# A change to a kernel

A Trainium2 kernel in raw Bass. Each change is traced through the code before it is run; then its result is given, and at the end why.

## The inputs

From the reference program:

~~~python
kernel_name = 'mk_xattn_ffn_d2_seqx_r4_4dfbb6'
~~~

The reference program's inputs, by name, type and shape:

~~~text
x: float32 [4, 512, 512]
ctx_2048: float32 [4, 512, 512]
L0_xattn_Wi: float32 [1536, 16]
L0_xattn_bi: float32 [16]
L0_xattn_Wf: float32 [1536, 16]
L0_xattn_bf: float32 [16]
L0_xattn_ln_scale: float32 [512]
L0_ffn_router_w: float32 [16, 512]
L0_ffn_e_bias: float32 [16]
L0_ffn_gate_up_proj: float32 [16, 384, 512]
L0_ffn_down_proj: float32 [16, 512, 192]
L0_ffn_shared_gate_w: float32 [192, 512]
L0_ffn_shared_up_w: float32 [192, 512]
L0_ffn_shared_down_w: float32 [512, 192]
L1_ffn_w_gate: float32 [2048, 512]
L1_ffn_w_up: float32 [2048, 512]
L1_ffn_w_down: float32 [512, 2048]
~~~

## The kernel

This version passes the check below. Parts that the changes do not touch are left out, as marked.

~~~python
from contextlib import ExitStack, contextmanager
from itertools import chain
import concourse.bass as bass
from concourse import mybir
F32 = mybir.dt.float32
F32R = mybir.dt.float32r
BF16 = mybir.dt.bfloat16
I32 = mybir.dt.int32
U32 = mybir.dt.uint32
ALU = mybir.AluOpType
ACT = mybir.ActivationFunctionType
AX = mybir.AxisListType
P = 128
B, S, E = 4, 512, 512
NT = B * S // P
CPB = S // P
# ... lines 17 to 21 left out
QSCALE = float(DH) ** -0.5
EPS_LN, EPS_H = 1e-5, 1e-6
NEG = -1e30
NE, TOPK, FI = 16, 4, 192
FH = FI // 2
MT = 256
SHARED_T = B * S // MT
ROUTED_T = (TOPK * B * S + NE * (MT - 1)) // MT
ETILES = SHARED_T + ROUTED_T
HALVES = 2 * ETILES
SHARED_ROWS = SHARED_T * MT
ROWS = ETILES * MT
ZROWS = (ROWS - SHARED_ROWS) // NT
ZP = ZROWS // 8
assert ZP * 8 * NT == ROWS - SHARED_ROWS and ZP <= P
HID = 2048
BLK = 256
NBLK = HID // BLK
# ... lines 40 to 46 stand in the diff
        self.eng, self.sem, self.base, self.n = eng, sem, 0, 0
    def __call__(self, ins):
        ins.then_inc(self.sem, 1)
        self.n += 1
        self.eng.wait_ge(self.sem, self.base + self.n)
    def tell(self, ins):
        ins.then_inc(self.sem, 1)
        self.n += 1
    def before(self, k):
        self.eng.wait_ge(self.sem, self.base + self.n - k)
# ... lines 57 to 64 left out
def done(n, credit=2):
    return n + 1 + credit
class Arena:
    def __init__(self, nc, at):
        self.nc, self.at = nc, at
# ... lines 70 to 77 left out
def build(nc, x, ctx, ctxT, Wi, bi, Wf, bf, ln_scale, router_wT, e_bias, gate_upT, downT,
          w_gateT, w_upT, w_downT, out, stop=99):
    with ExitStack() as stack:
        def sem(name):
            return stack.enter_context(nc.semaphore(name))
        base = (nc.sbuf_base + 63) // 64 * 64
        keep = Arena(nc, base)
        X = keep("X", [P, NT, E])
        ident = keep("ident", [P, P])
        stats = keep("stats", [P, NT, 6])
        mv = keep("mv", [P, NT, 2])
        std = keep("std", [P, NT])
        rstd = keep("rstd", [P, NT])
        gain = keep("gain", [P, NT, NH])
        statsx = keep("statsx", [P, CPB, 6])
        mvx = keep("mvx", [P, CPB, 2])
        stdx = keep("stdx", [P, CPB])
        rstdx = keep("rstdx", [P, CPB])
        eps = keep("eps", [P, 2])
        slot = keep("slot", [P, NT, TOPK], U32)
        ck = keep("ck", [P, NT, TOPK])
        etab = keep("etab", [1, ETILES + 1], I32)
        pA, pB, pC, pD = [stack.enter_context(nc.psum_tensor(f"p{n}", [P, 2, 512], F32)) for n in "ABCD"]
        M_dram = nc.dram_tensor("M_dram", (P, S), F32, kind="Internal").ap()
        Xs = nc.dram_tensor("Xs", (ROWS, E), F32, kind="Internal").ap()
        Ys = nc.dram_tensor("Ys", (ROWS, E), F32, kind="Internal").ap()
        a1 = Arena(nc, keep.at)
        qT = a1("qT", [P, NT, KC, P])
        tk = a1("tk", [P, 4, CPB, P])
        decB = a1("decB", [P, CPB, P])
        lnb = a1("lnb", [P, E])
# ... lines 109 to 111 left out
        zero = a1("zero", [P, E])
        wg = a1("wg", [P, 3 * KC, 64])
        gb = a1("gb", [64, 1])
        a1a = Arena(nc, a1.at)
# ... lines 116 to 151 left out
        xn2 = a2("xn2", [P, NT, E])
# ... lines 153 to 155 left out
        sc = a2("sc", [P, NT, NE])
# ... lines 157 to 181 left out
        texc = a2("texc", [P, NE])
        rowb = a2("rowb", [P, NE])
# ... lines 184 to 188 left out
        dn_raw = a3("dn_raw", [FH, 2, 2, E])
        gu_hi = a3("gu_hi", [P, 2, KC, 2 * FI], F32R)
        gu_lo = a3("gu_lo", [P, 2, KC, 2 * FI], F32R)
        dn_hi = a3("dn_hi", [FH, 2, 2, E], F32R)
        dn_lo = a3("dn_lo", [FH, 2, 2, E], F32R)
        xr = a3("xr", [P, 2, 2, E])
        x_hi = a3("x_hi", [P, 2, KC, P], F32R)
        x_lo = a3("x_lo", [P, 2, KC, P], F32R)
        sg = a3("sg", [P, 2, FI])
        hh = a3("hh", [P, 2, FI])
        h_hi = a3("h_hi", [FH, 2, 2, P], F32R)
# ... lines 200 to 206 stand in the diff
        v_hi = a4("v_hi", [P, KC, S], F32R)
        v_lo = a4("v_lo", [P, KC, S], F32R)
        qf = a4("qf", [P, CPB, E])
        q_hi = a4("q_hi", [P, CPB, E], F32R)
        q_lo = a4("q_lo", [P, CPB, E], F32R)
        sf = a4("sf", [P, KC, E])
        s_hi = a4("s_hi", [P, KC, E], F32R)
        s_lo = a4("s_lo", [P, KC, E], F32R)
        a5 = Arena(nc, keep.at)
        w_raw, w_hi, w_lo = [], [], []
        for p in range(2):
# ... lines 218 to 224 stand in the diff
        fsg = a5("fsg", [P, 2, 512])
        fh = a5("fh", [P, 2, 512])
        fh_hi = a5("fh_hi", [P, 2, HCB, 512], F32R)
        fh_lo = a5("fh_lo", [P, 2, HCB, 512], F32R)
# ... lines 229 to 242 left out
        arg_ready, C_ready, h1_read, stm_ready = sem("arg_ready"), sem("C_ready"), sem("h1_read"), sem("stm_ready")
        hc_ready, sq_used, var_ready = sem("hc_ready"), sem("sq_used"), sem("var_ready")
        qs_ready, v1_ready, D_ready, sq_ready, hl_ready, std_h_ready = [sem(n) for n in ("qs_ready", "v1_ready", "D_ready", "sq_ready", "hl_ready", "std_h_ready")]
        qe_ready, kw_ready, arg_masked, St_ready, St_decayed = [sem(n) for n in ("qe_ready", "kw_ready", "arg_masked", "St_ready", "St_decayed")]
        xn2_ready, rout_loaded = sem("xn2_ready"), sem("rout_loaded")
        sc_done, sc_ready, sel_ready, pos_done = sem("sc_done"), sem("sc_ready"), sem("sel_ready"), sem("pos_done")
        slots_ready, xs_written, etab_ready, shared_stored = [sem(n) for n in ("slots_ready", "xs_written", "etab_ready", "shared_stored")]
        ew_loaded = [sem(f"ew_loaded{p}") for p in range(2)]
        xr_loaded = [sem(f"xr_loaded{p}") for p in range(2)]
# ... lines 252 to 261 stand in the diff
        s_done, s_sig, s_hi_x, s_lo_x, o_done, o_added = [sem(n) for n in ("s_done", "s_sig", "s_hi_x", "s_lo_x", "o_done", "o_added")]
        xn4_ready, fT_done, f_hi_ready, f_lo_ready = [sem(n) for n in ("xn4_ready", "fT_done", "f_hi_ready", "f_lo_ready")]
        fw_loaded = [sem(f"fw_loaded{p}") for p in range(2)]
        fw_hi, fw_lo = sem("fw_hi"), sem("fw_lo")
        fgu, fsg_ready, fh_ready, fh_hi_ready, fh_lo_ready, fdn, fadd, next_stats = [
            sem(n) for n in ("fgu", "fsg_ready", "fh_ready", "fh_hi_ready", "fh_lo_ready", "fdn", "fadd", "next_stats")]
# ... lines 268 to 270 left out
        def stage_end(eng, k):
            eng.drain().then_inc(stage_done[k], 1)
            eng.wait_ge(stage_done[k], ENGINES)
# ... lines 274 to 277 left out
        def flat(ap):
            return ap.rearrange("p a b -> p (a b)")
# ... lines 280 to 283 left out
        def mlstm_tiles(loop):
            with loop(B - 1) as i:
                for k in range(1, CPB + 1):
                    yield i, k, True
            for k in range(1, CPB):
                yield B - 1, k, False
        def where(i, k):
            return CPB * i + k, i + k // CPB, k % CPB, k % 2, 48 * (2 * i + k // 2 + 1)
        E_LOOPS = (HALVES - 2) // 4 - 1
        S_LOOPS = 2 * SHARED_T // 4 - 1
        KEPT = 2 * S_LOOPS - 1
        def shared_steps(eng):
# ... lines 296 to 310 stand in the diff
        def batch_steps(loop):
            with loop(B - 1) as b:
                yield b, True
            yield B - 1, False
        UNITS = NBLK * B
        F_LOOPS = (UNITS - B) // 8
        def ffn_first():
            for k in range(1, B):
                yield 0, k, True
        def ffn_steps(eng):
            with eng.Fori(0, F_LOOPS) as i:
# ... lines 322 to 329 left out
        def _(sp):
            def store_X():
                for b in range(B):
                    sp.dma_start(out[b].rearrange("(i p) f -> p i f", p=P), X[:, CPB * b:CPB * (b + 1), :]).then_inc(out_written, 16)
                sp.wait_ge(out_written, 16 * B)
            for q in range(2):
                sp.sem_inc(ys_written[q], 16)
            for b in range(B):
                sp.dma_start(X[:, CPB * b:CPB * (b + 1), :],
                             x[b].rearrange("(i p) f -> p i f", p=P)).then_inc(x_loaded[b], 16)
                if b == 0:
# ... lines 341 to 346 left out
                    sp.dma_start(lnb[:, :], ln_scale.rearrange("(o f) -> o f", o=1).to_broadcast([P, E])).then_inc(small_loaded, 16)
# ... lines 348 to 350 left out
            sp.wait_ge(aM_ready, 1)
            sp.dma_start(M_dram, Mq[:, :]).then_inc(M_stored, 16)
            sp.wait_ge(M_stored, 16)
            stage_end(sp, 0)
            with sp.Fori(0, B) as b:
                for c in range(CPB):
                    p, t = c % 2, CPB * b + c
                    zrow = sp.snap(t * ZROWS + SHARED_ROWS)
                    sp.wait_ge(qk_done, done(NG * (t - 2) + 3, QK))
                    sp.dma_start(kT[:, p], ctxT[bass.ds(b, 1), :, c * P:(c + 1) * P].rearrange("o (k p) s -> p (o k) s", p=P)).then_inc(tile_loaded[p], 16)
                    sp.dma_start(cx[:, p], ctx[bass.ds(b, 1), c * P:(c + 1) * P, :].rearrange("o p f -> p (o f)")).then_inc(tile_loaded[p], 16)
                    sp.dma_start(Mb[:, p], M_dram[bass.ds(b * 32, NH), c * P:(c + 1) * P].unsqueeze(0).to_broadcast([P, NH, P])).then_inc(tile_loaded[p], 16)
                    sp.dma_start(Xs[bass.ds(zrow, ZROWS), :].rearrange("(r p) f -> p r f", p=ZP),
                                 zero[0:ZP, :].unsqueeze(1).to_broadcast([ZP, 8, E])).then_inc(zero_filled, 16)
            sp.wait_ge(zero_filled, 16 * NT)
            stage_end(sp, 1)
            sp.dma_start(rw[:, :, :], router_wT.rearrange("(k p) e -> p k e", p=P)).then_inc(rout_loaded, 16)
            sp.dma_start(eb[:, :], e_bias.rearrange("(o f) -> o f", o=1).to_broadcast([P, NE])).then_inc(rout_loaded, 16)
            def load_rows(i, m):
                p, n = m % 2, 2 * i + m
                if not isinstance(i, int):
                    n = sp.snap(n)
                row, turned = n * MT, done(2 * n - 3, 3)
                sp.wait_ge(xT_e, turned)
                sp.sem_inc(sp_note, 1)
                sp.dma_start(xr[:, p], Xs[bass.ds(row, MT), :].rearrange("(q p) f -> p q f", p=P)).then_inc(xr_loaded[p], 16)
            def load_weights(i, m, e=None):
                p, n = m % 2, 2 * i + m
                if not isinstance(i, int):
                    n = sp.snap(n)
                for s in (gw_hi, gw_lo, dw_hi, dw_lo):
                    sp.wait_ge(s, done(n - 2))
                sp.sem_inc(sp_note, 1)
                if e is None:
                    e = sp.value_load(etab[0:1, bass.ds(n, 1)], min_val=0, max_val=NE)
                sp.dma_start(gu_raw[:, p], gate_upT[bass.ds(e, 1)].rearrange("o p k f -> p (o k) f")).then_inc(ew_loaded[p], 16)
                sp.dma_start(dn_raw[:, p], downT[bass.ds(e, 1)].rearrange("o p j f -> p (o j) f")).then_inc(ew_loaded[p], 16)
            def store_half(i, k):
                u, q = 4 * i + k, k % 2
                sp.wait_ge(y_e, done(u))
                sp.dma_start(Ys[bass.ds(u * P, P), :], yo[:, q]).then_inc(ys_written[q], 16)
            load_weights(0, 0, e=0)
            load_weights(0, 1, e=0)
            sp.wait_ge(xn2_ready, NT)
            sp.dma_start(Xs[0:SHARED_ROWS, :].rearrange("(t p) f -> p t f", p=P), xn2[:, :, :]).then_inc(shared_stored, 16)
            sp.wait_ge(shared_stored, 16)
            for m in range(3):
# ... lines 398 to 416 stand in the diff
                    load_weights(i, k // 2 + 2)
# ... lines 418 to 441 stand in the diff
                blk = 2 * i + p
                sp.wait_ge(fw_hi, done(blk - 2))
                sp.wait_ge(fw_lo, done(blk - 2))
# ... lines 445 to 450 stand in the diff
                store_X()
                return
            load_block(0, 1)
            with sp.Fori(1, NBLK // 2) as i:
                for p in range(2):
                    load_block(i, p)
            for g in range(B):
                sp.wait_ge(fadd, done(4 * (UNITS - B + g) + 3, 4))
                sp.dma_start(out[g].rearrange("(i p) f -> p i f", p=P), X[:, CPB * g:CPB * (g + 1), :]).then_inc(out_written, 16)
            sp.wait_ge(out_written, 16 * B)
        @block.gpsimd
        def _(pool):
            for s in (hl_ready, kw_ready, arg_masked, St_ready, gw_lo, dw_lo, fw_lo, fh_lo_ready):
                pool.sem_inc(s, 2)
            steps = Steps(pool, pool_step)
            steps(pool.memset(wg[:, :, :], 0.0))
            pool.sem_inc(wg_zeroed, 1)
# ... lines 468 to 485 left out
            pool.sem_inc(consts_ready, 1)
            stage_end(pool, 0)
            steps(pool.memset(v1[:, :, :, :], 1.0))
            pool.sem_inc(consts_ready, 1)
            masked = pool.to_reg(NEG)
            def weighted_k(i, k):
                t, b, c, p, loads = where(i, k)
                if c < CPB - 1:
                    pool.wait_ge(tile_loaded[p], loads)
                    pool.wait_ge(qk_done, done(NG * (t - 2) + 3, QK))
                    pool.tensor_tensor(kw[:, p], heads(cx[:, p]), bc(tk[:, 1, c, bass.ds(b * 32, NH)], [P, NH, DH]),
                                       ALU.mult).then_inc(kw_ready, 1)
            def mask(i, k):
                t, b, c, p, loads = where(i, k)
                pool.wait_ge(arg_ready, done(t))
                pool.sem_inc(pool_note, 1)
                pool.affine_select(out=Dm[:, p], in_=Dm[:, p], compare_op=ALU.is_ge, fill=masked,
                                   base=0, pattern=[[0, NH], [1, P]], channel_multiplier=-1).then_inc(arg_masked, 1)
            def state(i, k):
                t, b, c, p, loads = where(i, k)
                if c < CPB - 1:
                    if c > 0:
                        pool.wait_ge(inter_done, done(3 * b + c - 1))
                        pool.tensor_tensor(St[:, :, :], St[:, :, :], bc(decB[:, c, bass.ds(b * 32, NH)], [P, NH, V1]),
                                           ALU.mult).then_inc(St_decayed, 1)
                        pool.wait_ge(St_decayed, 3 * b + c + 1)
                    pool.wait_ge(stm_ready, done(3 * b + c))
                    if c == 0:
                        pool.sem_inc(St_decayed, 1)
                        pool.sem_inc(St_ready, 1)
                    else:
                        pool.tensor_tensor(St[:, :, :], St[:, :, :], stm[:, :, :], ALU.add).then_inc(St_ready, 1)
            def scaled(i, k):
                t = CPB * i + k
                pool.wait_ge(sq_ready, done(t))
                pool.sem_inc(pool_note, 1)
                hc = heads_of(t)
                pool.tensor_tensor(hc, hc, heads(lnb[:, :]), ALU.mult).then_inc(hl_ready, 1)
# ... lines 524 to 537 left out
            for g in range(1, B):
# ... lines 539 to 541 left out
                pool.tensor_tensor(flat(X[:, gs, :]), flat(X[:, gs, :]), qT[:, gs].rearrange("p c k n -> p (c k n)"), ALU.add).then_inc(mixed, 1)
# ... lines 543 to 553 left out
            pool.sem_inc(consts_ready, 1)
            def gu_split(i, m):
                p, n = m % 2, 2 * i + m
                pool.wait_ge(gw_hi, done(n))
                pool.tensor_tensor(gu_lo[:, p], gu_raw[:, p], gu_hi[:, p].bitcast(F32), ALU.subtract).then_inc(gw_lo, 1)
            def dn_split(i, m):
                p, n = m % 2, 2 * i + m
                pool.wait_ge(dw_hi, done(n))
                pool.tensor_tensor(dn_lo[:, p], dn_raw[:, p], dn_hi[:, p].bitcast(F32), ALU.subtract).then_inc(dw_lo, 1)
            for m in range(2):
                gu_split(0, m)
                dn_split(0, m)
            for s in (gw_lo, dw_lo):
                pool.wait_ge(s, done(1))
                pool.sem_inc(s, KEPT)
            pool.wait_ge(slots_ready, 1)
            for t in range(NT):
                for k in range(TOPK):
# ... lines 572 to 578 stand in the diff
                    gu_split(i, (k + 2) // 2)
            stage_end(pool, 3)
            def gather(b, tiles):
                for i in tiles:
                    t = CPB * b + i
                    if b >= 1:
                        pool.wait_ge(g_used, t - CPB + 1)
                    for k in range(TOPK):
                        pool.indirect_dma_start(out=G[:, i, k, :], out_offset=None, in_=Ys,
                                                in_offset=bass.IndirectOffsetOnAxis(ap=slot[:, t, k:k + 1], axis=0)).then_inc(g_loaded[i], 16)
            gather(0, range(CPB))
            for b in range(B):
                pool.wait_ge(k_hi_x, b + 1)
                pool.tensor_tensor(k_lo[:, :, :], cr[:, 0], k_hi[:, :, :].bitcast(F32), ALU.subtract).then_inc(k_lo_x, 1)
# ... lines 593 to 608 left out
            h_split(0, 0)
            for i, k, looped in chain(ffn_first(), ffn_steps(pool)):
                h_split(i, k)
                if k % 4 == 2 and (looped or 2 * i + (k + 2) // 4 < NBLK):
# ... lines 613 to 619 stand in the diff
            def std_of(tiles):
                return act.activation(std[:, tiles], mv[:, tiles, 1], ACT.Sqrt, bias=eps[:, 0:1])
            act.wait_ge(consts_ready, 1)
            for b in range(B):
# ... lines 624 to 647 left out
            def spread_q(i, k):
# ... lines 649 to 653 left out
                ins.then_inc(qe_ready, 1)
                if c > 0:
                    act.activation(qs[:, p], qt, ACT.Copy, scale=QSCALE).then_inc(qs_ready, 1)
            def values(i, k):
# ... lines 658 to 660 left out
                act.activation(v1[:, p, :, 0:DH], heads(cx[:, p]), ACT.Copy).then_inc(v1_ready, 1)
            def decays(i, k):
                t, b, c, p, loads = where(i, k)
                act.wait_ge(arg_masked, done(t))
                act.activation(Dm[:, p], Dm[:, p], ACT.Exp).then_inc(D_ready, 1)
            def squares(i, k):
                t = CPB * i + k
                act.wait_ge(hc_ready, done(t))
                act.wait_ge(sq_used, done(t - 1))
                act.sem_inc(act_note, 1)
                act.activation(sq[:, :, :], heads_of(t), ACT.Square).then_inc(sq_ready, 1)
# ... lines 672 to 685 left out
            act.activation(flat(gain[:, :, :]), flat(vsum[:, :, :]), ACT.Sqrt).then_inc(std_h_ready, 1)
            stage_end(act, 1)
            for t in range(NT):
# ... lines 689 to 692 left out
                if t >= 2:
                    act.wait_ge(sc_done, t - 1)
                act.activation(flat(xT2[:, t % 2]), pA[:, t % 2], ACT.Copy).then_inc(xT_kept, 1)
            def gu_split(i, m):
                p, n = m % 2, 2 * i + m
                act.wait_ge(ew_loaded[p], weights_loaded(i, m))
                act.wait_ge(gu_e, done(2 * n - 3, 3))
                act.activation(gu_hi[:, p], gu_raw[:, p], ACT.Copy).then_inc(gw_hi, 1)
            def dn_split(i, m):
                p, n = m % 2, 2 * i + m
                act.wait_ge(ew_loaded[p], weights_loaded(i, m))
                act.wait_ge(dn_e, done(2 * n - 3, 3))
                act.activation(dn_hi[:, p], dn_raw[:, p], ACT.Copy).then_inc(dw_hi, 1)
            def x_split(i, k):
# ... lines 707 to 709 left out
                act.activation(flat(x_hi[:, q]), pA[:, q], ACT.Copy).then_inc(x_hi_e, 1)
            def silu(i, k):
                u, q = 4 * i + k, k % 2
                act.wait_ge(gu_e, done(u, 3))
                act.wait_ge(hh_e, done(u - 2))
                act.activation(sg[:, q], pB[:, q, 0:FI], ACT.Silu).then_inc(sg_e, 1)
            def h_split(i, k):
                u, q = 4 * i + k, k % 2
                act.wait_ge(hT_e, done(u))
                act.wait_ge(dn_e, done(u - 2, 3))
                act.activation(flat(h_hi[:, q]), pC[0:FH, q, 0:2 * P], ACT.Copy).then_inc(h_hi_e, 1)
# ... lines 721 to 737 stand in the diff
            for s in (gw_hi, dw_hi):
                act.wait_ge(s, done(1))
                act.sem_inc(s, KEPT)
            x_split(0, 0)
# ... lines 742 to 757 stand in the diff
            def k_split(b):
                act.wait_ge(k_loaded, 16 * (b + 1))
                act.activation(k_hi[:, :, :], cr[:, 0], ACT.Copy).then_inc(k_hi_x, 1)
            def v_split(b):
# ... lines 762 to 772 left out
            for b, more in batch_steps(lambda n: act.Fori(0, n)):
                for n in range(KC):
                    act.wait_ge(s_done, KC * b + n + 1)
                    act.activation(sf[:, n], pA[:, n % 2], ACT.Sigmoid, scale=XSCALE).then_inc(s_sig, 1)
# ... lines 777 to 799 left out
            def gated(i, k):
                v = 8 * i + k
                for j in range(HCB):
                    act.wait_ge(fgu, done(HCB * v + j))
                    act.wait_ge(fh_ready, done(HCB * v + j - 2))
                    act.activation(fsg[:, j], pA[:, j], ACT.Silu).then_inc(fsg_ready, 1)
                for j in range(HCB):
                    act.wait_ge(fh_ready, done(HCB * v + j))
# ... lines 808 to 812 left out
            for i, k, looped in ffn_first():
# ... lines 814 to 817 left out
                    w_split(0, 1)
            for i, k, looped in ffn_steps(act):
                gated(i, k)
                if k % 4 == 2 and (looped or 2 * i + (k + 2) // 4 < NBLK):
# ... lines 822 to 828 stand in the diff
            def gates_keep(b):
                dve.wait_ge(gates_done, b + 1)
                dve.tensor_scalar(IG[32 * b:32 * b + NH, :], pC[0:NH, b % 2], gb[0:NH, 0:1], None, ALU.add)
                dve.tensor_scalar(FG[32 * b:32 * b + NH, :], pC[32:32 + NH, b % 2], gb[32:32 + NH, 0:1], None, ALU.add).then_inc(gates_kept, 1)
# ... lines 833 to 845 left out
            dve.tensor_tensor(wg[:, KC:2 * KC, :], wg[:, KC:2 * KC, :], wg[:, 2 * KC:, :], ALU.add).then_inc(wg_ready, 1)
# ... lines 847 to 867 left out
            dve.tensor_tensor_scan(Mq[:, :], onesf[:, :], Aq[:, :], -3e38, ALU.mult, ALU.max).then_inc(aM_ready, 1)
# ... lines 869 to 872 left out
            dve.tensor_scalar(mneg[:, :], Mq[:, P - 1:S:P], -1.0, None, ALU.mult).then_inc(aM_ready, 1)
# ... lines 874 to 879 left out
            def exponents(i, k):
                t, b, c, p, loads = where(i, k)
                dve.wait_ge(tile_loaded[p], loads)
                dve.tensor_tensor(Dm[:, p], bc(tk[:, 3, c, bass.ds(b * 32, NH)], [P, NH, P]), Mb[:, p], ALU.subtract).then_inc(arg_ready, 1)
            def weights(i, k, groups):
                t, b, c, p, loads = where(i, k)
                dve.wait_ge(D_ready, done(t))
                dve.wait_ge(intra_done, done(t - 2))
                for j in groups:
                    dve.wait_ge(qk_done, done(NG * t + j, QK))
                    dve.tensor_tensor(Cm[:, p, HPG * j:HPG * (j + 1), :], Dm[:, p, HPG * j:HPG * (j + 1), :],
                                      pA[:, j % 2].rearrange("p (i s) -> p i s", i=HPG), ALU.mult).then_inc(C_ready, 1)
            def state_part(i, k):
                t, b, c, p, loads = where(i, k)
                if c < CPB - 1:
# ... lines 895 to 900 left out
                    dve.tensor_tensor(part[:, :, :].rearrange("p (j h) e -> p j (h e)", j=2), pD[:, :, 0:8 * V1],
                                      mask264[:, :, :].rearrange("p h e -> p (h e)").unsqueeze(1).to_broadcast([P, 2, 8 * V1]),
                                      ALU.mult).then_inc(stm_ready, 1)
# ... lines 904 to 906 left out
            def gather_heads(i, k):
# ... lines 908 to 910 left out
                if c == 0:
                    dve.tensor_copy(H1, OUT).then_inc(h1_read, 1)
                else:
# ... lines 914 to 916 left out
                    dve.tensor_tensor(H1, H1, OUT, ALU.add).then_inc(h1_read, 1)
# ... lines 918 to 924 left out
            def variance(i, k):
                t = CPB * i + k
                dve.wait_ge(sq_ready, done(t))
                dve.tensor_reduce(vsum[:, bass.ds(t, 1), :].rearrange("p o h -> p (o h)"), sq[:, :, :], AX.X, ALU.add).then_inc(sq_used, 1)
# ... lines 929 to 944 left out
            dve.wait_ge(sq_used, done(NT - 1))
# ... lines 946 to 954 left out
            dve.tensor_scalar(vs, vs, EPS_H, None, ALU.add).then_inc(var_ready, 1)
# ... lines 956 to 959 left out
            def gained(g):
                gs = slice(CPB * g, CPB * (g + 1))
                hy = qT[:, gs].rearrange("p c k n -> p c (k n)").rearrange("p c (h d) -> p c h d", h=NH)
                dve.tensor_tensor(hy, hy, bc(gain[:, gs, :], [P, CPB, NH, DH]), ALU.mult).then_inc(scaled_heads, 1)
# ... lines 964 to 971 left out
            def norm_r(g):
# ... lines 973 to 976 left out
                for t in range(CPB * g, CPB * (g + 1)):
                    normed(xn2[:, t, :], t).then_inc(xn2_ready, 1)
            gained(0)
            dve.wait_ge(scaled_heads, 1)
            dve.tensor_tensor(flat(X[:, 0:CPB, :]), flat(X[:, 0:CPB, :]), qT[:, 0:CPB].rearrange("p c k n -> p (c k n)"), ALU.add).then_inc(mixed, 1)
# ... lines 982 to 991 left out
            dve.wait_ge(sc_ready, 1)
# ... lines 993 to 1004 left out
            dve.tensor_tensor(selb[:, :, :], pr[:, :, :], eq[:, :, :], ALU.add).then_inc(sel_ready, 1)
            steps(dve.tensor_tensor(pr4[:, :, :, :], oh[:, :, :, :], sc[:, :, :].unsqueeze(1).to_broadcast([P, TOPK, NT, NE]), ALU.mult))
            steps(dve.tensor_reduce(ckr[:, :, :], pr4[:, :, :, :], AX.X, ALU.add))
            steps(dve.tensor_reduce(csum[:, :], ckr[:, :, :].rearrange("p k t -> p t k"), AX.X, ALU.add))
            steps(dve.tensor_scalar(csum[:, :], csum[:, :], 1e-20, None, ALU.add))
            steps(dve.reciprocal(crec[:, :], csum[:, :]))
            dve.tensor_tensor(ck[:, :, :], ckr[:, :, :].rearrange("p k t -> p t k"), bc(crec[:, :], [P, NT, TOPK]), ALU.mult)
            dve.wait_ge(pos_done, 1)
            steps(dve.tensor_copy(cnt[:, :, :], pC[:, 1, 256:512].rearrange("p (t e) -> p e t", e=NE)))
            steps(dve.tensor_tensor_scan(flat(incl[:, :, :]), flat(d0[:, :, :]), flat(cnt[:, :, :]), 0.0, ALU.mult, ALU.add))
            steps(dve.tensor_tensor(excl[:, :, :], incl[:, :, :], cnt[:, :, :], ALU.subtract))
            steps(dve.tensor_tensor(nt8[:, :, :], bc(incl[:, :, NT - 1], [P, NE, 8]), iota256[:, :].unsqueeze(1).to_broadcast([P, NE, 8]), ALU.is_gt))
            steps(dve.tensor_reduce(nte[:, :], nt8[:, :, :], AX.X, ALU.add))
            steps(dve.tensor_tensor_scan(tinc[:, :], ton[:, :], nte[:, :], 0.0, ALU.mult, ALU.add))
            steps(dve.tensor_tensor(texc[:, :], tinc[:, :], nte[:, :], ALU.subtract))
            steps(dve.tensor_scalar(rowb[:, :], texc[:, :], float(MT), float(SHARED_ROWS), ALU.mult, ALU.add))
            steps(dve.tensor_tensor(excl[:, :, :], excl[:, :, :], bc(rowb[:, :], [P, NE, NT]), ALU.add))
            steps(dve.tensor_tensor(full[:, :, :], pC[:, 1, 0:256].rearrange("p (t e) -> p t e", e=NE), excl[:, :, :].rearrange("p e t -> p t e"), ALU.add))
            steps(dve.tensor_tensor(pr4[:, :, :, :], oh[:, :, :, :], full[:, :, :].unsqueeze(1).to_broadcast([P, TOPK, NT, NE]), ALU.mult))
            steps(dve.tensor_reduce(slf[:, :, :], pr4[:, :, :, :], AX.X, ALU.add))
            dve.tensor_copy(slot[:, :, :], slf[:, :, :].rearrange("p k t -> p t k")).then_inc(slots_ready, 1)
            steps(dve.tensor_scalar(texc[:, :], texc[:, :], float(SHARED_T), None, ALU.add))
            steps(dve.tensor_tensor(ecmp[:, :, :], bc(iotan[:, :], [1, ETILES + 1, NE]),
                                    texc[0:1, :].unsqueeze(1).to_broadcast([1, ETILES + 1, NE]), ALU.is_ge))
            steps(dve.tensor_reduce(ecf[:, :], ecmp[:, :, :], AX.X, ALU.add))
            dve.tensor_copy(etab[:, :], ecf[:, :]).then_inc(etab_ready, 1)
            def x_split(i, k):
                u, q = 4 * i + k, k % 2
                dve.wait_ge(x_hi_e, done(u))
                dve.tensor_tensor(flat(x_lo[:, q]), pA[:, q], flat(x_hi[:, q]).bitcast(F32), ALU.subtract).then_inc(x_lo_e, 1)
            def gate(i, k):
                u, q = 4 * i + k, k % 2
                dve.wait_ge(sg_e, done(u))
                dve.wait_ge(hT_e, done(u - 2))
                dve.tensor_tensor(hh[:, q], sg[:, q], pB[:, q, FI:2 * FI], ALU.mult).then_inc(hh_e, 1)
            def h_split(i, k):
                u, q = 4 * i + k, k % 2
                dve.wait_ge(h_hi_e, done(u))
                dve.tensor_tensor(flat(h_lo[:, q]), pC[0:FH, q, 0:2 * P], flat(h_hi[:, q]).bitcast(F32), ALU.subtract).then_inc(h_lo_e, 1)
# ... lines 1044 to 1068 stand in the diff
                            steps.tell(ins)
                        else:
                            ins.then_inc(g_used, 1)
            def measure(b):
                dve.wait_ge(g_used, CPB * (b + 1))
                dve.sem_inc(dve_note, 1)
                for i in range(CPB):
                    ins = dve.bn_stats(statsx[:, i, :], token_rows(CPB * b + i))
                steps(ins)
                dve.sem_inc(dve_note, 1)
# ... lines 1079 to 1086 left out
            def norm_tiles(b, tiles):
                for i in tiles:
                    dve.tensor_scalar(qf[:, i, :], token_rows(CPB * b + i), mvx[:, i, 0:1], rstdx[:, i:i + 1],
                                      ALU.subtract, ALU.mult).then_inc(qf_ready, 1)
# ... lines 1091 to 1100 left out
            def add_x(b, tiles):
                for i in tiles:
                    dve.wait_ge(o_done, done(CPB * b + i))
                    dve.tensor_tensor(token_rows(CPB * b + i), token_rows(CPB * b + i), pB[:, i % 2], ALU.add).then_inc(o_added, 1)
            def stats_next(b, tiles):
                dve.wait_ge(o_added, done(CPB * b + tiles[-1]))
                dve.sem_inc(dve_note, 1)
                for i in tiles:
                    dve.bn_stats(stats[:, bass.ds(CPB * b + i, 1), :].rearrange("p o f -> p (o f)"), token_rows(CPB * b + i)).then_inc(next_stats, 1)
# ... lines 1110 to 1146 left out
            def gate_f(i, k):
                for j in range(HCB):
# ... lines 1149 to 1151 left out
                    dve.tensor_tensor(fh[:, j], fsg[:, j], pB[:, j], ALU.mult).then_inc(fh_ready, 1)
            def add_f(i, k):
                v = 8 * i + k
                for tt in range(CPB):
                    t = CPB * (k % 4) + tt
                    dve.wait_ge(fdn, done(4 * v + tt, 20))
                    dve.tensor_tensor(X[:, t, :], X[:, t, :], (pC, pD)[tt // 2][:, tt % 2], ALU.add).then_inc(fadd, 1)
# ... lines 1159 to 1175 left out
        def _(pe):
# ... lines 1177 to 1216 left out
            pe.matmul(pC[:, 0], onesf[:, 0:P], flat(DG[:, :, :]), start=True, stop=True).then_inc(tok_done, 1)
            stage_end(pe, 0)
            def products(i, k):
                t, b, c, p, loads = where(i, k)
                pe.wait_ge(tile_loaded[p], loads)
                pe.wait_ge(qe_ready, done(t))
                for j in range(NG):
                    pe.wait_ge(C_ready, done(NG * t + j - 2))
                    pe.matmul(pA[:, j % 2], kT[:, p, j], flat(qe[:, p, j]), start=True, stop=True).then_inc(qk_done, 1)
                    if j == 1:
                        state_products(i, k)
                for h in range(NH):
                    if h % HPG == 0:
                        pe.wait_ge(C_ready, done(NG * t + h // HPG))
                    ins = pe.matmul(pB[:, h // 8, h % 8 * V1:(h % 8 + 1) * V1], Cm[:, p, h, :], v1[:, p, h, :], start=True, stop=True)
                ins.then_inc(intra_done, 1)
            def state_products(i, k):
                t, b, c, p, loads = where(i, k)
                pe.wait_ge(h1_read, done(t - 1))
                w = HPG * V1
                if c > 0:
                    pe.wait_ge(qs_ready, done(3 * b + c - 1))
# ... lines 1239 to 1243 left out
                pe.wait_ge(v1_ready, done(t))
                if c < CPB - 1:
                    pe.wait_ge(kw_ready, done(3 * b + c))
                    pe.wait_ge(stm_ready, done(3 * b + c - 1))
# ... lines 1248 to 1255 left out
            def scores(t):
# ... lines 1257 to 1259 left out
                ins.then_inc(sc_done, 1)
# ... lines 1261 to 1275 left out
            pe.matmul(pC[:, 1, 256:512], onesb[:, :], flat(selb[:, :, :]), start=True, stop=True).then_inc(pos_done, 1)
            def x_turn(i, k):
                u, q, wp = 4 * i + k, k % 2, k // 2 % 2
                pe.wait_ge(xr_loaded[wp], 16 * (i + k // 4 + 1))
                pe.wait_ge(x_lo_e, done(u - 2))
# ... lines 1281 to 1283 left out
            def gate_up(i, k):
                u, q, wp, n = 4 * i + k, k % 2, k // 2 % 2, 2 * i + k // 2
                pe.wait_ge(x_lo_e, done(u))
                pe.wait_ge(gw_lo, done(n))
                pe.wait_ge(hh_e, done(u - 2))
                product3(pB[:, q, 0:2 * FI], [((x_hi[:, q, c], x_lo[:, q, c]), (gu_hi[:, wp, c], gu_lo[:, wp, c])) for c in range(KC)]).then_inc(gu_e, 1)
            def h_turn(i, k):
                u, q = 4 * i + k, k % 2
                pe.wait_ge(hh_e, done(u))
                pe.wait_ge(h_lo_e, done(u - 2))
# ... lines 1294 to 1316 stand in the diff
                for n in range(KC):
                    pe.wait_ge(s_sig, done(KC * b + n - 2))
                    cols = slice(n * P, (n + 1) * P)
                    product3(pA[:, n % 2], [((q_hi[:, i, cols], q_lo[:, i, cols]), (k_hi[:, i], k_lo[:, i])) for i in range(CPB)],
                             [(q_lo_x, CPB * b + i + 1) for i in range(CPB)] if n == 0 else ()).then_inc(s_done, 1)
                pe.wait_ge(v_lo_x, b + 1)
                for i in range(CPB):
                    pe.wait_ge(o_added, done(CPB * b + i - 2))
                    rows = slice(i * P, (i + 1) * P)
                    product3(pB[:, i % 2], [((v_hi[:, n, rows], v_lo[:, n, rows]), (s_hi[:, n], s_lo[:, n])) for n in range(KC)],
# ... lines 1327 to 1341 left out
            def gate_up_f(i, k):
                v, wp, tok = 8 * i + k, k // 4 % 2, slice(k % 4 * 512, (k % 4 + 1) * 512)
                pe.wait_ge(fw_lo, done(2 * i + k // 4))
                for j in range(HCB):
                    pe.wait_ge(fh_ready, done(HCB * v + j - 2))
# ... lines 1347 to 1389 left out
def layout(inputs):
# ... lines 1391 to 1393 left out
    down = np.concatenate([g["L0_ffn_shared_down_w"][None], g["L0_ffn_down_proj"]])
# ... lines 1395 to 1406 left out
~~~

## The check

Each version is built for the chip and then run in the instruction-level simulator with its race detector on. The run must end, and the outputs must be finite and agree with the reference within bounds. A version can fail by a data race, a semaphore race, a deadlock, NaN or inf, wrong values, a read of memory that it has not written, or a refusal by the build. The simulator fills memory that was never written with NaN and refuses most reads of bytes that still belong to an earlier tile. The race detector takes semaphore waits and drains, with what follows from them, as order. Queue order serves between TensorE's matmuls and transposes, except in the row-tile case below; on another engine it does not order a compute instruction's write after an earlier compute instruction's read, whatever the distance. It also counts as data races, when nothing orders them, two engines on one PSUM bank and 32-partition quadrant, reads included; two matmuls from different row tiles of one tiling mode into one bank and quadrant; and two Pool instructions in which different Q7 cores both read or both write the same 16 partitions, the cores being counted from each operand's start partition. A wait on an engine's compute instruction covers its earlier compute instructions. Most reads of SBUF or PSUM bytes last written under another tensor's name are refused, padding included.

## Change 1, to the kernel above

~~~diff
--- before.py
+++ after.py
@@ -40,7 +40,7 @@
 HCB = BLK // P
 XSCALE = float(S) ** -0.5
 QK = 6
-X_STEPS = 18
+X_STEPS = 14
 MLSTM_STEPS = 11
 class Steps:
     def __init__(self, eng, sem):
@@ -200,7 +200,7 @@
         h_lo = a3("h_lo", [FH, 2, 2, P], F32R)
         yo = a3("yo", [P, 2, E])
         a4 = Arena(nc, keep.at)
-        G = a4("G", [P, CPB, TOPK + 1, E])
+        G = a4("G", [P, CPB, TOPK, E])
         cr = a4("cr", [P, 2, CPB, E])
         k_hi = a4("k_hi", [P, CPB, E], F32R)
         k_lo = a4("k_lo", [P, CPB, E], F32R)
@@ -218,7 +218,7 @@
             w_raw.append(a5(f"w_raw{p}", [P, 3, KC * BLK]))
             w_hi.append(a5(f"w_hi{p}", [P, 3, KC * BLK], F32R))
             w_lo.append(a5(f"w_lo{p}", [P, 3, KC * BLK], F32R))
-            assert p or a5.at <= keep.at + CPB * (TOPK + 1) * E * 4
+            assert p or a5.at <= keep.at + 4 * (CPB * TOPK * E + CPB * E)
         f_hi = a5("f_hi", [P, KC, NT * P], F32R)
         f_lo = a5("f_lo", [P, KC, NT * P], F32R)
         xn4 = a5("xn4", [P, CPB, E])
@@ -252,10 +252,9 @@
         gw_hi, gw_lo, dw_hi, dw_lo = sem("gw_hi"), sem("gw_lo"), sem("dw_hi"), sem("dw_lo")
         xT_e, x_hi_e, x_lo_e = sem("xT_e"), sem("x_hi_e"), sem("x_lo_e")
         gu_e, sg_e, hh_e = sem("gu_e"), sem("sg_e"), sem("hh_e")
-        hT_e, h_hi_e, h_lo_e, dn_e, y_e = sem("hT_e"), sem("h_hi_e"), sem("h_lo_e"), sem("dn_e"), sem("y_e")
+        hT_e, h_hi_e, h_lo_e, dn_e, y_e, y_added = [sem(n) for n in ("hT_e", "h_hi_e", "h_lo_e", "dn_e", "y_e", "y_added")]
         ys_written = [sem(f"ys_written{q}") for q in range(2)]
         g_loaded = [sem(f"g_loaded{i}") for i in range(CPB)]
-        gs_loaded = [sem(f"gs_loaded{i}") for i in range(CPB)]
         g_used, k_loaded, v_loaded = sem("g_used"), sem("k_loaded"), sem("v_loaded")
         k_hi_x, k_lo_x, v_hi_x, v_lo_x = [sem(n) for n in ("k_hi_x", "k_lo_x", "v_hi_x", "v_lo_x")]
         mvx_ready, stdx_ready, qf_ready, q_hi_x, q_lo_x = [sem(n) for n in ("mvx_ready", "stdx_ready", "qf_ready", "q_hi_x", "q_lo_x")]
@@ -296,15 +295,15 @@
             with eng.Fori(0, S_LOOPS) as i:
                 for k in range(1, 5):
                     yield i, k, True
+        def border_steps():
+            for k in range(1, 5):
+                yield S_LOOPS, k, True
         def routed_steps(eng):
-            with eng.Fori(S_LOOPS, E_LOOPS) as i:
+            with eng.Fori(S_LOOPS + 1, E_LOOPS) as i:
                 for k in range(1, 5):
                     yield i, k, True
             for k in range(1, HALVES - 4 * E_LOOPS):
                 yield E_LOOPS, k, False
-        def both_steps(eng):
-            yield from shared_steps(eng)
-            yield from routed_steps(eng)
         def weights_loaded(i, m):
             skipped = 0 if isinstance(i, int) and 2 * i + m < 2 else S_LOOPS - m % 2
             return 32 * (i + m // 2 + 1 - skipped)
@@ -398,19 +397,16 @@
                 load_rows(0, m)
             load_weights(S_LOOPS, 1, e=0)
             with sp.Fori(0, S_LOOPS - 1) as i:
-                for k in range(1, 5):
-                    if k % 2 == 0:
-                        load_rows(i, k // 2 + 2)
-                    store_half(i, k - 1)
-            for k in range(1, 5):
-                if k == 2:
-                    load_rows(S_LOOPS - 1, 3)
-                if k == 4:
-                    sp.wait_ge(etab_ready, 1)
-                    load_weights(S_LOOPS - 1, 4)
-                    sp.wait_ge(xs_written, 16 * NT * TOPK)
-                    load_rows(S_LOOPS - 1, 4)
-                store_half(S_LOOPS - 1, k - 1)
+                for m in (3, 4):
+                    load_rows(i, m)
+            load_rows(S_LOOPS - 1, 3)
+            sp.wait_ge(etab_ready, 1)
+            load_weights(S_LOOPS - 1, 4)
+            sp.wait_ge(xs_written, 16 * NT * TOPK)
+            load_rows(S_LOOPS - 1, 4)
+            for m in (3, 4):
+                load_rows(S_LOOPS, m)
+                load_weights(S_LOOPS, m)
             for i, k, looped in routed_steps(sp):
                 if k % 2 == 0 and (looped or 2 * i + k // 2 + 2 < ETILES):
                     load_rows(i, k // 2 + 2)
@@ -418,24 +414,17 @@
                 store_half(i, k - 1)
             store_half(0, HALVES - 1)
             for q in range(2):
-                sp.wait_ge(ys_written[q], 16 * (ETILES + 1))
+                sp.wait_ge(ys_written[q], 16 * (ETILES - SHARED_T + 1))
             stage_end(sp, 3)
             def load_k(b):
                 sp.dma_start(cr[:, 0], ctx[bass.ds(b, 1)].rearrange("o (i p) f -> p (o i) f", p=P)).then_inc(k_loaded, 16)
             def load_v(b):
                 sp.dma_start(cr[:, 1], ctxT[bass.ds(b, 1)].rearrange("o (k p) s -> p (o k) s", p=P)).then_inc(v_loaded, 16)
-            def load_shared(b, i):
-                sp.dma_start(G[:, i, TOPK, :], Ys[bass.ds((CPB * b + i) * P, P), :]).then_inc(gs_loaded[i], 16)
-            for i in range(CPB):
-                load_shared(0, i)
             load_k(0)
             load_v(0)
             with sp.Fori(0, B - 1) as b:
                 sp.wait_ge(k_lo_x, b + 1)
                 load_k(b + 1)
-                for i in range(CPB):
-                    sp.wait_ge(g_used, CPB * b + i + 1)
-                    load_shared(b + 1, i)
                 sp.wait_ge(v_lo_x, b + 1)
                 load_v(b + 1)
             def load_block(i, p):
@@ -445,6 +434,7 @@
                 for m, w in enumerate((w_gateT, w_upT, w_downT)):
                     sp.dma_start(w_raw[p][:, m], w[bass.ds(blk, 1)].rearrange("o p f -> p (o f)")).then_inc(fw_loaded[p], 16)
             sp.wait_ge(g_used, NT)
+            sp.wait_ge(k_lo_x, B)
             load_block(0, 0)
             stage_end(sp, 4)
             if stop <= 4:
@@ -572,7 +562,7 @@
                     pool.indirect_dma_start(out=Xs, out_offset=bass.IndirectOffsetOnAxis(ap=slot[:, t, k:k + 1], axis=0),
                                             in_=xn2[:, t, :], in_offset=None).then_inc(xs_written, 16)
             gu_split(S_LOOPS, 1)
-            for i, k, looped in routed_steps(pool):
+            for i, k, looped in chain(border_steps(), routed_steps(pool)):
                 if k % 2 == 1 and (looped or 2 * i + (k + 1) // 2 < ETILES):
                     dn_split(i, (k + 1) // 2)
                 if k % 2 == 0 and (looped or 2 * i + (k + 2) // 2 < ETILES):
@@ -613,7 +603,8 @@
                     w_split(i, (k + 2) // 4)
         @block.scalar
         def _(act):
-            for s in (qe_ready, qs_ready, v1_ready, D_ready, sq_ready, gw_hi, dw_hi, x_hi_e, sg_e, h_hi_e, y_e,
+            act.sem_inc(y_e, 2 + 2 * SHARED_T)
+            for s in (qe_ready, qs_ready, v1_ready, D_ready, sq_ready, gw_hi, dw_hi, x_hi_e, sg_e, h_hi_e,
                       s_sig, fw_hi, fsg_ready, fh_hi_ready):
                 act.sem_inc(s, 2)
             steps = Steps(act, act_step)
@@ -721,17 +712,19 @@
             def y_keep(i, k):
                 u, q = 4 * i + k, k % 2
                 act.wait_ge(dn_e, done(u, 3))
-                act.wait_ge(ys_written[q], 16 * (2 * i + k // 2 + 1))
+                act.wait_ge(ys_written[q], 16 * (2 * i + k // 2 + 1 - SHARED_T))
                 act.activation(yo[:, q], pD[:, q], ACT.Copy).then_inc(y_e, 1)
-            def step(i, k, looped):
+            def step(i, k, looped, routed, stored):
                 h_split(i, k - 1)
                 if looped or 4 * i + k + 1 < HALVES:
                     x_split(i, k + 1)
-            def step_end(i, k):
+                if routed and k % 2 == 1 and (looped or 2 * i + (k + 1) // 2 < ETILES):
+                    dn_split(i, (k + 1) // 2)
+                if routed and k % 2 == 0 and (looped or 2 * i + (k + 2) // 2 < ETILES):
+                    gu_split(i, (k + 2) // 2)
                 silu(i, k)
-                y_keep(i, k - 1)
-            act.wait_ge(sc_done, NT)
-            act.activation(flat(sc[:, :, :]), pC[:, 0, 0:NT * NE], ACT.Sigmoid).then_inc(sc_ready, 1)
+                if stored:
+                    y_keep(i, k - 1)
             for m in range(2):
                 gu_split(0, m)
                 dn_split(0, m)
@@ -742,16 +735,12 @@
             x_split(0, 1)
             silu(0, 0)
             for i, k, looped in shared_steps(act):
-                step(i, k, looped)
-                step_end(i, k)
+                step(i, k, looped, routed=False, stored=False)
             gu_split(S_LOOPS, 1)
+            for i, k, looped in border_steps():
+                step(i, k, looped, routed=True, stored=False)
             for i, k, looped in routed_steps(act):
-                step(i, k, looped)
-                if k % 2 == 1 and (looped or 2 * i + (k + 1) // 2 < ETILES):
-                    dn_split(i, (k + 1) // 2)
-                if k % 2 == 0 and (looped or 2 * i + (k + 2) // 2 < ETILES):
-                    gu_split(i, (k + 2) // 2)
-                step_end(i, k)
+                step(i, k, looped, routed=True, stored=True)
             h_split(0, HALVES - 1)
             y_keep(0, HALVES - 1)
             stage_end(act, 3)
@@ -822,7 +811,7 @@
                     w_split(i, (k + 2) // 4)
         @block.vector
         def _(dve):
-            for s in (arg_ready, C_ready, h1_read, stm_ready, hc_ready, sq_used, x_lo_e, hh_e, h_lo_e, o_added, fh_ready):
+            for s in (arg_ready, C_ready, h1_read, stm_ready, hc_ready, sq_used, y_added, x_lo_e, hh_e, h_lo_e, o_added, fh_ready):
                 dve.sem_inc(s, 2)
             dve.sem_inc(fadd, 4)
             steps = Steps(dve, dve_step)
@@ -1044,25 +1033,33 @@
             x_split(0, 0)
             x_split(0, 1)
             gate(0, 0)
-            for i, k, looped in both_steps(dve):
+            def add_shared(i, k):
+                u, q = 4 * i + k, k % 2
+                dve.wait_ge(dn_e, done(u, 3))
+                Xu = X[:, bass.ds(u, 1), :].rearrange("p o f -> p (o f)")
+                dve.tensor_tensor(Xu, Xu, pD[:, q], ALU.add).then_inc(y_added, 1)
+            def step(i, k, looped):
                 h_split(i, k - 1)
                 if looped or 4 * i + k + 1 < HALVES:
                     x_split(i, k + 1)
                 gate(i, k)
+            for i, k, looped in chain(shared_steps(dve), border_steps()):
+                step(i, k, looped)
+                add_shared(i, k - 1)
+            for i, k, looped in routed_steps(dve):
+                step(i, k, looped)
             h_split(0, HALVES - 1)
             stage_end(dve, 3)
             def token_rows(t):
                 return X[:, bass.ds(t, 1), :].rearrange("p o f -> p (o f)")
             def combine(b, tiles):
                 for i in tiles:
-                    t = CPB * b + i
-                    dve.wait_ge(gs_loaded[i], 16 * (b + 1))
                     dve.wait_ge(g_loaded[i], 16 * TOPK * (b + 1))
-                    steps.tell(dve.tensor_tensor(token_rows(t), token_rows(t), G[:, i, TOPK, :], ALU.add))
                 for k in range(TOPK):
                     for i in tiles:
                         t = CPB * b + i
-                        steps.before(len(tiles) - 1 if k < TOPK - 1 else len(tiles) - 1 - tiles.index(i))
+                        if k > 0:
+                            steps.before(len(tiles) - 1 if k < TOPK - 1 else len(tiles) - 1 - tiles.index(i))
                         ins = dve.scalar_tensor_tensor(out=token_rows(t), in0=G[:, i, k, :], scalar=ck[:, bass.ds(t, 1), k],
                                                        in1=token_rows(t), op0=ALU.mult, op1=ALU.add)
                         if k < TOPK - 1:
@@ -1294,23 +1291,28 @@
                 for c in range(2):
                     ins = pe.transpose(pC[0:FH, q, c * P:(c + 1) * P], hh[:, q, c * FH:(c + 1) * FH], ident[:, :])
                 ins.then_inc(hT_e, 1)
-            def down(i, k):
+            def down(i, k, read_by):
                 u, q, wp, n = 4 * i + k, k % 2, k // 2 % 2, 2 * i + k // 2
                 pe.wait_ge(h_lo_e, done(u))
                 pe.wait_ge(dw_lo, done(n))
-                pe.wait_ge(y_e, done(u - 2))
+                pe.wait_ge(read_by, done(u - 2))
                 product3(pD[:, q], [((h_hi[:, q, c], h_lo[:, q, c]), (dn_hi[:, wp, c], dn_lo[:, wp, c])) for c in range(2)]).then_inc(dn_e, 1)
             x_turn(0, 0)
             x_turn(0, 1)
             gate_up(0, 0)
-            for i, k, looped in both_steps(pe):
+            def step(i, k, looped, read_by):
                 h_turn(i, k - 1)
                 if looped or 4 * i + k + 1 < HALVES:
                     x_turn(i, k + 1)
                 gate_up(i, k)
-                down(i, k - 1)
+                down(i, k - 1, read_by)
+            for i, k, looped in chain(shared_steps(pe), border_steps()):
+                step(i, k, looped, y_added)
+            pe.wait_ge(y_added, done(2 * SHARED_T - 1))
+            for i, k, looped in routed_steps(pe):
+                step(i, k, looped, y_e)
             h_turn(0, HALVES - 1)
-            down(0, HALVES - 1)
+            down(0, HALVES - 1, y_e)
             stage_end(pe, 3)
             with pe.Fori(0, B) as b:
                 pe.wait_ge(k_lo_x, b + 1)
~~~

### Trace

1. Hunks in order.
- `X_STEPS` goes from 18 to 14.
- `G` loses its fifth slot, so `cr` and what follows move down. The `assert` is rewritten.
- Semaphore `y_added` is new and `gs_loaded` is gone.
- `border_steps` is new, `routed_steps` starts at `S_LOOPS + 1`, and `both_steps` is gone.
- SP no longer stores shared halves. It loads border rows and weights directly, and `ys_written` has a new final count.
- `load_shared` is gone, and `sp.wait_ge(k_lo_x, B)` is added.
- Pool chains `border_steps`.
- ACT presets `y_e` with 2 + 2*SHARED_T, offsets `ys_written` in `y_keep`, and merges `step` and `step_end`. The `sc_done` wait and the Sigmoid activation that wrote `sc` and incremented `sc_ready` leave its code.
- DVE presets `y_added`, gains `add_shared` (reads `pD`, updates `X`), and `combine` drops the shared term.
- PE `down` takes `read_by`, with a wait on `y_added` between the loops.

2. Constants. SHARED_T = 2048/256 = 8. ROUTED_T = (8192 + 4080)//256 = 47. ETILES = 55 and HALVES = 110. E_LOOPS = 108//4 - 1 = 26, S_LOOPS = 3, KEPT = 5.

3. Space and the assert. `CPB * (TOPK + 1) * E * 4` and `4 * (CPB * TOPK * E + CPB * E)` are both 40960 bytes. `w_raw`, `w_hi` and `w_lo` of p = 0 take 3 * 12288 = 36864 bytes, so they fit. `G` now ends at 32768, so this block reaches 4096 bytes into `cr[:, 0]`. Could `load_block(0, 0)` overwrite `cr[:, 0]` under its readers? Only the first buffer, `w_raw[0]` (bytes 0 to 12287), is written by that DMA, and that lies within `G`. The later split buffers overlap `cr[:, 0]`, and SP also waits for `k_lo_x` B before it continues. Space gives no fault.

4. Which halves does DVE add? `add_shared(i, k - 1)` runs with i = 0..2 and k = 1..4, giving u = 0..11. The border with i = 3 gives u = 12..15. That is sixteen halves for NT = 16. Shared rows come from `Xs[0:SHARED_ROWS, :].rearrange("(t p) f -> p t f")`, so half u is token tile u, and `X[:, bass.ds(u, 1), :]` matches. The operands are one SBUF and one PSUM input with an fp32 output in SBUF, which is legal on VectorE.

5. `pD` handover. `down(u)` in the shared and border loops waits for `y_added` at done(u - 2) = u + 1. The preset of 2 covers u = 0 and 1, and u = 2 needs 3, which arrives with add_shared(0). Before the routed loop, `done(2 * SHARED_T - 1)` = done(15) = 18 = 2 + 16. But the border loop calls `down(3, k - 1)`, so its last half is 15, and that DVE add does not depend on PE work of the routed loop: the wait closes. The first routed down is u = 16 and needs `y_e` at done(14) = 17, against a preset of 18. Half 18 needs done(16) = 19, the first `y_keep`.

6. Stores. `y_keep(4, 0)` needs `ys_written[0]` at 16*(8 + 0 + 1 - 8) = 16, which SP presets. SP's first `store_half(4, 0)` waits for `y_e` at 19. The last, u = 109, needs 16*(54 + 1 - 8) = 752 = 16 + 46*16. The final wait is 16*48, and each parity has 47 stores plus the preset. These counts agree.

7. SP's border loads. The old routed loop at i = 3 loaded rows m = 3 at k = 2 and m = 4 at k = 4. The new `for m in (3, 4)` does the same for rows and weights, and their waits (`xT_e`, `gw_hi`, `gw_lo`, `dw_hi`, `dw_lo`) are still fed by the border steps on ACT, Pool and PE.

8. `combine`. Each tile now makes three `tell` increments, so four tiles make 12 where they made 16. The 18 to 14 change agrees. At k = 0 no `before` is issued, since the earlier write of the token row lies behind `stage_end` 3 or an earlier wait. Nothing of `G[:, i, TOPK, :]` is read any more.

9. The removed ACT pair. The old code, before `for m in range(2): gu_split(0, m)`, ran `act.wait_ge(sc_done, NT)` and `act.activation(flat(sc[:, :, :]), pC[:, 0, 0:NT * NE], ACT.Sigmoid).then_inc(sc_ready, 1)`. Does the new code hold it elsewhere? The hunk's added lines are the changed `ys_written` wait in `y_keep`, `def step(...)`, two routed splits, and `if stored: y_keep`. The next ACT hunk adds only the step loops. No other hunk adds a line with `sc_ready` or writes `sc`. Left-out lines are untouched, and the one printed increment of `sc_ready` is the removed one. Those unseen lines include ACT's four at the head of the transpose loop; they come before that iteration's `xT_kept` and cannot hold the sigmoid of all NT tiles.

10. Who needs `sc_ready`? DVE has `dve.wait_ge(sc_ready, 1)` ahead of selection. Nothing increments the semaphore from 0, so DVE stops there. `sel_ready` is never raised, so the `pos_done` matmul over `selb` has no inputs and PE stops at the selection; `slots_ready` and `etab_ready` stay 0 too. Pool stops at `pool.wait_ge(slots_ready, 1)`. ACT runs `gu_split(0, *)`, then `x_split(0, 0)` needs `xT_e` from `x_turn`, which PE issues after the `pos_done` matmul. SP goes on until its rows or `etab_ready` hold it. No engine can free another.

11. If the wait were somehow met, `sc` would be read, as at `pr4 = oh * sc`, without any writer. That comes later than the wait.

12. Order of X accesses, briefly. DVE's norm reads of `X` feed `xn2_ready`, which reaches PE's scores. `add_shared` waits for `dn_e`, later than all of that, so no race would come first.

13. Weighing. The counts, banks and addresses of the main move all hold together. The one certain fault is the lost sigmoid with its `sc_ready` increment, which stops DVE on every schedule before any expert work. The forecast is a hang, with the unwritten `sc` only behind it.

Verdict before the run: it deadlocks (chance of passing: 3 in 100).

### Result

The version deadlocked.

~~~text
DeadlockException: Deadlock detected!
simulate(): machine quiescent with 17 timeline(s) still parked — deadlock:
  core 0 I-1033: parked on SemWait { wait: SyncWait { sync_type: semaphore, id: 167, ant_name: Some("slots_ready"), wait_mode: sem_ge_imm, wait_value: Some(1), wait_reg: None }, receive_overhead_ns: 8 }
  core 0 I-2016: parked on SemWait { wait: SyncWait { sync_type: semaphore, id: 179, ant_name: Some("xT_e"), wait_mode: sem_ge_imm, wait_value: Some(4), wait_reg: None }, receive_overhead_ns: 4 }
  core 0 I-3516: parked on SemWait { wait: SyncWait { sync_type: semaphore, id: 164, ant_name: Some("sc_ready"), wait_mode: sem_ge_imm, wait_value: Some(1), wait_reg: None }, receive_overhead_ns: 7 }
[cut]
~~~

## Trying a fix

Steps 9 and 10 found this fault. I-3516 is DVE's `sc_ready` wait at 1; I-1033 is Pool's `slots_ready` wait at 1; I-2016, parked on `xT_e` at 4, is likely ACT's `x_split(0, 0)`. The printed list is cut after three of 17 timelines.

~~~diff
--- before.py
+++ after.py
@@ -726,4 +726,6 @@
                 if stored:
                     y_keep(i, k - 1)
+            act.wait_ge(sc_done, NT)
+            act.activation(flat(sc[:, :, :]), pC[:, 0, 0:NT * NE], ACT.Sigmoid).then_inc(sc_ready, 1)
             for m in range(2):
                 gu_split(0, m)
~~~

The two lines return to their old place, after the transpose copies and before the first `gu_split`, so `sc` is written and `sc_ready` reaches 1. DVE can then select, and PE, Pool and SP follow. The expert stage now runs for the first time: 16 adds into `X`, `y_e` preset 18, 47 stores per parity and 12 `tell` increments recount correctly. The remaining risk is a fault hidden there or in a left-out line. Chance of passing: 90 in 100.

The patched version passed the check.

The run confirms that the two restored lines end the deadlock and that the expert stage passes behind them; the patched version was not run on a chip. The patch cures the fault, since `sc` is written again before `sc_ready` rises. It gives up no part of the change. Naming `x_split(0, 0)` for I-2016 was a guess, marked likely, because that function's waits are left out.

## Why change 1 failed

The rule that decides comes from the code: a wait for 1 on a semaphore that starts at 0 and that nothing raises cannot end. Before the change, the removed activation both wrote `sc` and raised the semaphore, and its own `act.wait_ge(sc_done, NT)` held it behind PE's scores. A chip would hang too, since the Trainium skill's page "Debugging Trainium Hangs" names unsatisfiable semaphore waits as a usual cause (not run).

The trace in hindsight. The forecast was right. Step 9 decided it by finding that no added line holds the sigmoid, and step 10 followed the stop to the other engines.

Step 3 is false in "The later split buffers overlap `cr[:, 0]`" as far as `w_hi[0]` goes: with `G` ending at 32768, it spans 12288 to 24575 and lies within `G`. Of the p = 0 buffers only `w_lo[0]`, 24576 to 36863, reaches into `cr[:, 0]`, by 4096 bytes.

Step 9's remark on ACT's four unseen lines, and step 10's stop of PE at the selection, rested partly on left-out lines; the results agree with both.

Step 11's unwritten `sc` is cured in the patched version by the same two lines. The first run never reached the `y_added`, `y_e` and `ys_written` counts; the patched version ran through them and passed, as steps 5 and 6 had counted.

To carry over. When a change merges or rewrites helper functions next to straight-line code, list each removed line that increments a semaphore or writes a buffer, and before tracing the intended change find its new home, or see that its waits and readers went with it, as those of `gs_loaded` did; a remaining wait that the start value and the remaining increments cannot meet hangs.
